# A change to a kernel

A Trainium2 kernel in raw Bass. Each change is traced through the code before it is run; then its result is given, and at the end why.

## The inputs

From the reference program:

~~~python
kernel_name = 'mk_macaron_d1_jaxref_r8_92c561'
_drawn_inputs = setup_inputs
def setup_inputs(seed: int=0):
    np.random.seed(seed)
    _w = jnp.asarray
    def _L0_attn_setup():
        import jax, jax.numpy as jnp
        import numpy as np
        B, L, D_INNER, N_STATE, DT_RANK = (2, 128, 256, 16, 64)
        key = jax.random.key(seed)
        k0, k1, k2, k3 = jax.random.split(key, 4)
        x = jax.random.normal(k0, (B, L, D_INNER), dtype=jnp.float32)
        W_x = jax.random.normal(k1, (DT_RANK + 2 * N_STATE, D_INNER), dtype=jnp.float32) * 0.02
        W_dt = jax.random.uniform(k2, (D_INNER, DT_RANK), minval=-0.1, maxval=0.1, dtype=jnp.float32)
        inv_dt_min = float(np.log(np.expm1(0.001)))
        inv_dt_max = float(np.log(np.expm1(0.1)))
        b_dt = jax.random.uniform(k3, (D_INNER,), minval=inv_dt_min, maxval=inv_dt_max, dtype=jnp.float32)
        A_log = jnp.log(jnp.broadcast_to(jnp.arange(1, N_STATE + 1, dtype=jnp.float32), (D_INNER, N_STATE)))
        D = jnp.ones((D_INNER,), dtype=jnp.float32)
        return {'x': x, 'W_x': W_x, 'W_dt': W_dt, 'b_dt': b_dt, 'A_log': A_log, 'D': D}
    _L0_attn_in = _L0_attn_setup()
    def _L0_ffn_setup():
        import jax, jax.numpy as jnp
        import numpy as np
        SEQ, BS, D, F, E = (128, 2, 256, 256, 8)
        key = jax.random.key(seed)
        ks = jax.random.split(key, 8)
        s = 0.02
        return {'hidden_states': jax.random.normal(ks[0], (SEQ, BS, D), jnp.float32), 'router_w': jax.random.normal(ks[1], (D, E), jnp.float32) * s, 'gate_w': jax.random.normal(ks[2], (E, D, F), jnp.float32) * s, 'up_w': jax.random.normal(ks[3], (E, D, F), jnp.float32) * s, 'down_w': jax.random.normal(ks[4], (E, F, D), jnp.float32) * s, 'shared_gate_w': jax.random.normal(ks[5], (D, F), jnp.float32) * s, 'shared_up_w': jax.random.normal(ks[6], (D, F), jnp.float32) * s, 'shared_down_w': jax.random.normal(ks[7], (F, D), jnp.float32) * s}
    _L0_ffn_in = _L0_ffn_setup()
    _d = {'L0_attn_x': _L0_attn_in['x'], 'L0_attn_W_x': _L0_attn_in['W_x'], 'L0_attn_W_dt': _L0_attn_in['W_dt'], 'L0_attn_b_dt': _L0_attn_in['b_dt'], 'L0_attn_A_log': _L0_attn_in['A_log'], 'L0_attn_D': _L0_attn_in['D'], 'L0_ffn_router_w': _L0_ffn_in['router_w'], 'L0_ffn_gate_w': _L0_ffn_in['gate_w'], 'L0_ffn_up_w': _L0_ffn_in['up_w'], 'L0_ffn_down_w': _L0_ffn_in['down_w'], 'L0_ffn_shared_gate_w': _L0_ffn_in['shared_gate_w'], 'L0_ffn_shared_up_w': _L0_ffn_in['shared_up_w'], 'L0_ffn_shared_down_w': _L0_ffn_in['shared_down_w']}
    _x0 = _d['L0_attn_x']
    _d['L0_attn_x'] = jax.random.normal(jax.random.fold_in(jax.random.key(seed), 1), (4, 512, 256), dtype=_x0.dtype)
    del _x0
    return _d
def setup_inputs(seed=0):
    import zlib
    import numpy as np
    out = dict(_drawn_inputs(seed))
    spreads = {'L0_attn_D': (1.0, 0.2)}
    factors = {'L0_attn_W_x': 4.722,
     'L0_attn_W_dt': 8.0,
     'L0_attn_b_dt': 7.197,
     'L0_attn_A_log': 6.79,
     'L0_ffn_router_w': 8.0,
     'L0_ffn_gate_w': 8.0,
     'L0_ffn_up_w': 8.0,
     'L0_ffn_down_w': 8.0,
     'L0_ffn_shared_gate_w': 4.54,
     'L0_ffn_shared_up_w': 4.483,
     'L0_ffn_shared_down_w': 4.482}
    for name, (base, spread) in spreads.items():
        noise = np.random.default_rng([zlib.crc32(name.encode()), seed]).standard_normal(out[name].shape)
        drawn = base * np.exp(spread * noise) if base else spread * noise
        out[name] = jnp.asarray(drawn.astype(out[name].dtype))
    for name, factor in factors.items():
        out[name] = (out[name] * factor).astype(out[name].dtype)
    return out
~~~

## The kernel

This version passes the check below. Parts that the changes do not touch are left out, as marked.

~~~python
from contextlib import ExitStack
import concourse.bass as bass
from concourse import mybir
ALU = mybir.AluOpType
ACT = mybir.ActivationFunctionType
AX = mybir.AxisListType
F32 = mybir.dt.float32
BF16 = mybir.dt.bfloat16
I32 = mybir.dt.int32
U32 = mybir.dt.uint32
P = 128
LN_EPS = 1e-5
def macaron_kernel(nc, x, w_xT, w_dtT, b_dt, a_log, d_skip, router_w, gate_w, up_w, down_w,
                   sh_gate_w, sh_up_w, sh_down_w, out):
    BATCH, L, D = x.shape
    E, _, F = gate_w.shape
    R = w_dtT.shape[0]
    N = a_log.shape[1]
    KC = D // P
    LT = L // P
    GT = BATCH * LT
    TOK = GT * P
    RUNS = 2
    NR = GT + E - 1
    WIDE = (D, 2 * D)
    XR = 7
    AHEAD = 3
    RING = 4
    TURNS = 3
    STATES = BATCH * N
    DIAGONAL = (2, 5, 6, 7)
    BY_DVE = (((2, 2, LT, 1, 1, LT, LT, LT, 0, 0, 0, 1, 0, 0, 0, 0),) + ((1, 1, LT, 0, 0, LT, LT, LT, 0, 0, 0, 1, 0, 0, 0, 0),) * 2
              + ((1, 1, 2, 1, 1, 1, 1, 0, 1, 1, 1, 0, 1, 1, 1, 1),))
    ROUTES = (2, 8, 13)
    SINGLE = ((5, 7, 8, 9), (4, 5, 6, 7))
    DRAINS = (10, 16, 19)
    SHARED = E
    assert D == F == KC * P and L == 512 and GT == 16 and E == 8 and NR == 23 and N == 16
    x_rows = x.rearrange("b l d -> (b l) d").rearrange("(t p) d -> p t d", p=P)
    rows = [nc.dram_tensor(f"rows{r}", [TOK, WIDE[r]], F32, kind="Internal").ap() for r in range(RUNS)]
    row_tiles = [t.rearrange("(t p) w -> p t w", p=P) for t in rows]
    pairs = rows[1].rearrange("t (h d) -> (t h) d", h=2)
    token_out = nc.dram_tensor("token_out", [TOK, D], F32, kind="Internal").ap()
    c_dram = nc.dram_tensor("c_dram", [BATCH, N, L], F32, kind="Internal").ap()
    out_flat = out.rearrange("b l d -> (b l) d")
    token_out_tiles = token_out.rearrange("(t p) d -> p t d", p=P)
    with ExitStack() as ctx:
        def sb(name, shape, dt=F32):
            return ctx.enter_context(nc.sbuf_tensor(name, shape, dt))
        def sem(name):
            return ctx.enter_context(nc.semaphore(name))
# ... lines 52 to 67 left out
        before = sb("before", [P, P], BF16)
# ... lines 69 to 128 left out
        pair = [ctx.enter_context(nc.psum_tensor(f"bank{2 * i}", [P, 2, 512], F32)) for i in range(4)]
        bank = [pair[i // 2][:, i % 2, :] for i in range(8)]
        H = bank[0:2]
        T, Y = bank[2], bank[3]
        YA = bank[6:8]
        YS = bank[4:6]
        DBX = (pair[0], pair[2])
        YR = (Y, YS[0])
        SEQ = [b[:, 0:2 * NR].rearrange("p (c j) -> p c j", c=2) for b in (YA[0], T)]
        B_T = Y[:, 0:BATCH * LT * N].rearrange("p (b i n) -> p b i n", b=BATCH, i=LT)
        LG = [b.rearrange("p (i e) -> p i e", e=E) for b in (YS[0][:, 0:GT * E], Y[:, 256:256 + GT * E])]
        RANKS = (YS[1][:, 0:E * GT], Y[:, 0:E * GT])
        COUNTS = (YS[1][:, E * GT:2 * E * GT], Y[:, E * GT:2 * E * GT])
# ... lines 142 to 174 left out
        c_in = [sem(f"c_in{u}") for u in range(RING)]
        sc_da, sc_act, sc_dve, sc_dbx, sc_h, sc_g, sc_tp, sc_x = (
            sem(f"sc_{s}") for s in ("da", "act", "dve", "dbx", "h", "g", "tp", "x"))
        sc_last = sem("sc_last")
        def pj_bank(b, k):
            return H[k] if b == 0 else T
        def rest_bank(b, k):
            return YA[k] if b == 0 else T
        def turn_bank(c, q):
            return ((T, Y), (T, Y if q < 2 else T), (T, T))[c][q % 2]
        def shared_banks(r, b, fo):
            return (H[0], H[1]) if fo == 0 else (YS[0], YS[1]) if r == 1 else (YA[0], YA[1]) if b in (0, 3) else (T, Y)
        def hidden_rows(r, b):
            return sg_h if (r, b) == (0, 3) else sh_h[:, b % 2]
        def shared_out(r, q):
            return YA[q % 2] if r == 1 or q // 2 == 1 else YS[q % 2]
        def states_by(engine, s):
            return sum(engine in (("dve",) if v else ()) + (("act",) if v < LT else ()) for v in sum(BY_DVE, ())[0:s])
        def by_diagonal(s):
            return s // N < BATCH - 1 and s % N in DIAGONAL
        def half(h):
            return slice(h * L // 2, (h + 1) * L // 2)
        def last_one(s):
            return s == STATES - 1
        def seq(b):
            return slice((b % 2) * L, (b % 2 + 1) * L)
        block = ctx.enter_context(nc.Block())
        def uses(u):
            return len(range(u, NR, 4))
        def xr_uses(u):
            return len(range(u, NR, XR))
        @block.sync
        def _(sp):
            def rows_of(b):
                return slice(b * LT, (b + 1) * LT)
# ... lines 210 to 227 left out
            def xn_rows(r):
                for b in range(BATCH):
                    if b < BATCH - 1:
                        sp.wait_ge(rt_act, (GT - LT) * r + LT * (b + 1))
                    else:
                        sp.wait_ge(rt_pool, LT * (r + 1))
                    sp.dma_start(row_tiles[r][:, rows_of(b), 0:D], xn[:, rows_of(b), :]).then_inc(xn_out, 16)
            def rest_rows(b):
                sp.wait_ge(sh_x, GT // 2 + LT // 2 * (b + 1))
                sp.dma_start(row_tiles[1][:, rows_of(b), D:], x_sb[:, rows_of(b), :]).then_inc(rest_out, 16)
            def rows_out(b):
                sp.wait_ge(pj_copy, b + 1)
                sp.dma_start(c_dram[b], proj[R + N:]).then_inc(c_rows, 16)
            def c_load(s):
                if s % N == 0:
                    sp.wait_ge(c_rows, 16 * (s // N + 1))
                if s >= RING:
                    sp.wait_ge(sc_g, s - RING + 1)
                sp.dma_start(c_sb[:, s % RING, :], c_dram[s // N, s % N:s % N + 1, :].to_broadcast([P, L])).then_inc(c_in[s % RING], 16)
# ... lines 247 to 265 left out
        def _(pool):
            chain = [0]
            def link(ins):
                chain[0] += 1
                ins.then_inc(pool_chain, 1)
                pool.wait_ge(pool_chain, chain[0])
# ... lines 272 to 289 left out
            def rstd_of(c, b):
                tiles = slice(b * LT, (b + 1) * LT)
                pool.wait_ge(ln_stats, BATCH * c + b + 1)
                link(nc.gpsimd.tensor_scalar(var_eps[:, tiles], mv[:, tiles, 1], 1.0, LN_EPS, ALU.mult, ALU.add))
                nc.gpsimd.tensor_tensor(rstd[:, tiles], var_eps[:, tiles], neg_half[:], ALU.pow).then_inc(ln_rstd, 1)
            def normalise(c, b, only=None):
                pool.wait_ge(ln_rstd, BATCH * c + b + 1)
                for i in range(LT * b, LT * (b + 1)) if only is None else (LT * b + only,):
                    nc.gpsimd.tensor_scalar(xn[:, i], x_sb[:, i, :], mv[:, i, 0:1], rstd[:, i:i + 1],
                                            ALU.subtract, ALU.mult).then_inc(ln_xn, 1)
            def experts(r):
# ... lines 301 to 307 left out
                def gather_half(j, h, done):
                    nc.gpsimd.indirect_dma_start(
                        out=xr[:, j, h * D:(h + 1) * D], out_offset=None, in_=pairs,
                        in_offset=bass.IndirectOffsetOnAxis(ap=row_pair[:, h, j:j + 1], axis=0),
                        bounds_check=2 * TOK - 1, oob_is_err=False).then_inc(done[j], 16)
# ... lines 313 to 315 left out
                if r == 0:
# ... lines 317 to 319 left out
                    for j in range(XR):
                        gather(j)
                else:
                    pool.wait_ge(rt_pair, 1)
                    pool.wait_ge(xn_out, 16 * BATCH * 2)
# ... lines 325 to 343 left out
            def combine(b):
                if b == 1:
                    pool.wait_ge(sh_x, LT)
                pool.wait_ge(back_in[b], 16)
                tiles = slice(LT * b, LT * (b + 1))
                nc.gpsimd.tensor_tensor(x_sb[:, tiles], xn[:, tiles], x_sb[:, tiles], ALU.add).then_inc(back_x[b], 1)
            def scan(b):
                for n in range(N):
# ... lines 352 to 362 left out
                    if b == 0 and n in SINGLE[0]:
                        normalise(1, BATCH - 1, SINGLE[0].index(n))
                    if b > 0 and n == (3 if b < BATCH - 1 else 2):
                        rstd_of(2, b - 1)
                    if 0 < b < BATCH - 1 and n in SINGLE[1]:
# ... lines 368 to 388 left out
        def _(act):
            def ln_copy(c, q):
                act.wait_ge(ln_tp, (GT // 2) * c + q + 1)
                src = turn_bank(c, q).rearrange("p (i k t) -> p i k t", i=2, k=KC)
                dst = xnT[:, :, 2 * q * P:(2 * q + 2) * P].rearrange("p k (i t) -> p i k t", i=2)
                nc.scalar.activation(dst, src, ACT.Copy).then_inc(ln_xnT, 1)
            def ln_copies(c, b):
                for q in range(2 * b, 2 * b + 2):
                    ln_copy(c, q)
# ... lines 398 to 410 left out
                def tanh(j):
                    act.wait_ge(ff_gu, NR * r + j + 1)
                    if r > 0 or j >= 2:
                        act.wait_ge(ff_mul, NR * r + j - 1)
                    nc.scalar.activation(th[:, j % 2], H[j % 2][:, 0:F], ACT.Tanh, scale=0.5).then_inc(ff_tanh, 1)
                def copy(j):
                    act.wait_ge(ff_tp, NR * r + j + 1)
                    nc.scalar.activation(tt[:, j % 2, 0:KC], T[:, 0:KC * P].rearrange("p (a t) -> p a t", t=P),
                                         ACT.Copy).then_inc(ff_tpc, 1)
# ... lines 420 to 430 left out
            def scale(r, b):
                act.wait_ge(rt_score, r + 1)
                for i in range(LT * b, LT * (b + 1)):
                    nc.scalar.activation(xn[:, i], xn[:, i], ACT.Copy, scale=score[:, 2, i:i + 1]).then_inc(rt_act, 1)
            def route(r):
                act.wait_ge(rt_top, r + 1)
                nc.scalar.activation(score[:, 0], top[:], ACT.Exp, scale=-1.0).then_inc(rt_exp, 1)
            def project_copy(b):
                act.wait_ge(pj_all, b + 1)
                if b > 0:
                    act.wait_ge(c_rows, 16 * b)
                    act.wait_ge(pj_bt, b)
                nc.scalar.activation(proj, pj_bank(b, 0)[0:R + 2 * N, :], ACT.Copy).then_inc(pj_copy, 1)
            def project_abs(b, k):
                act.wait_ge(pj_z, KC * b + k + 1)
                if b > 0:
                    act.wait_ge(pj_rest, KC * b)
                nc.scalar.activation(w_exp[:, k], pj_bank(b, k), ACT.Abs, bias=b_sb[:, k:k + 1]).then_inc(pj_abs, 1)
                if b > 0:
                    nc.scalar.activation(dt_sb[:, k, seq(b)], pj_bank(b, k), ACT.Relu, bias=b_sb[:, k:k + 1]).then_inc(pj_max, 1)
            def project_exp(b):
                act.wait_ge(pj_abs, KC * (b + 1))
                nc.scalar.activation(w_exp[:], w_exp[:], ACT.Exp, scale=-1.0).then_inc(pj_exp, 1)
            def project_ln(b):
                act.wait_ge(pj_exp, b + 2)
                act.wait_ge(pj_sum, KC * b)
                nc.scalar.activation(log_w, w_exp[:], ACT.Ln, bias=1.0).then_inc(pj_ln, 1)
            def first_exp(k):
                act.wait_ge(pj_abs, k + 1)
                nc.scalar.activation(w_exp[:, k], w_exp[:, k], ACT.Exp, scale=-1.0).then_inc(pj_exp, 1)
            def first_ln(h):
                act.wait_ge(pj_exp, KC)
                nc.scalar.activation(log_w[:, :, half(h)], w_exp[:, :, half(h)], ACT.Ln, bias=1.0).then_inc(pj_ln, 1)
            def first_relu(h):
                for k in range(KC):
                    step = nc.scalar.activation(dt_sb[:, k, half(h)], pj_bank(0, k)[:, half(h)], ACT.Relu, bias=b_sb[:, k:k + 1])
                step.then_inc(pj_max, 1)
            def decay(s):
                if s >= RING:
                    act.wait_ge(sc_h, s - RING + 1)
                for k in range(KC):
                    nc.scalar.activation(da[:, s % RING, k, 1:L], dt_sb[:, k, seq(s // N)][:, 1:L], ACT.Exp,
                                         scale=a_neg[:, k, s % N:s % N + 1]).then_inc(sc_da, 1)
            def outer(s):
                b, n = divmod(s, N)
                mine = LT - BY_DVE[b][n]
                if mine == 0:
                    return
                if s >= TURNS:
                    act.wait_ge(sc_dbx, s - TURNS + 1)
                act.wait_ge(pj_btc, b + 1)
                act.wait_ge(pj_dtx, 2 * b + (mine + 1) // 2)
                for i in range(mine):
                    step = nc.scalar.activation(dbx_t[:, s % TURNS, i, :], dtx_t[:, b % 2, i, :], ACT.Copy, scale=b_t[:, b, i, n:n + 1])
                step.then_inc(sc_act, 1)
            def ahead(s):
                if s % N == 0:
                    act.wait_ge(pj_dt, KC * (s // N + 1))
                decay(s)
                outer(s)
            def scan(b):
                more = b + 1 < BATCH
                for n in range(N):
                    if N * b + n + AHEAD < STATES:
                        ahead(N * b + n + AHEAD)
                    if b == 0 and n == 0:
                        ln_copy(1, 5)
                    if more and (b, n) in ((0, 1), (2, 0)):
                        project_copy(b + 1)
                    halves = (3, 5) if b == 0 else (1, 2)
                    if more and n in halves:
                        project_abs(b + 1, halves.index(n))
                    if more and n == halves[1] + 1:
                        project_exp(b + 1)
                    if more and n == halves[1] + 2:
                        project_ln(b + 1)
                    if b == 0 and n == 15:
                        project_copy(2)
                    if b == 1 and n in (13, 14):
                        ln_copy(1, n - 7)
                    if b == 2 and n >= 13:
                        ln_copy(2, n - 13)
                    if b == 3 and n == 0:
                        ln_copy(2, 3)
                    if b == 3 and n in (10, 11):
                        ln_copy(2, n - 6)
            ln_copies(0, 0)
            shared_tanh(0, 0, 0)
            for b in range(1, BATCH):
                ln_copies(0, b)
            route(0)
            scale(0, 0)
            shared_tanh(0, 0, 1)
            scale(0, 1)
            scale(0, 2)
            for fo in range(KC):
                shared_tanh(0, 1, fo)
            routed(0)
            act.wait_ge(a_log_in, 16)
            nc.scalar.activation(a_exp[:], a_in[:], ACT.Exp).then_inc(a_ready, 1)
            act.wait_ge(a_ready, 1)
            nc.scalar.activation(a_neg[:], a_exp[:], ACT.Copy, scale=-1.0).then_inc(a_ready, 1)
            for fo in range(KC):
                shared_tanh(0, 2, fo)
            for fo in range(KC):
                shared_tanh(0, 3, fo)
            ln_copies(1, 0)
            project_copy(0)
            for k in range(KC):
                project_abs(0, k)
                first_exp(k)
            for h in range(2):
                first_ln(h)
            for h in range(2):
                first_relu(h)
            nc.scalar.preload_act_table_set("exp_and_others")
            act.wait_ge(a_ready, 2)
            for s in range(AHEAD):
                ahead(s)
                ln_copy(1, s + 2)
            for b in range(BATCH):
                scan(b)
            for fo in range(KC):
                shared_tanh(1, 0, fo)
            shared_tanh(1, 1, 0)
            ln_copies(2, BATCH - 1)
            route(1)
            shared_tanh(1, 1, 1)
            for b in range(BATCH - 1):
                scale(1, b)
                shared_tanh(1, 2 + b // KC, b % KC)
            shared_tanh(1, 3, 1)
            routed(1)
        @block.tensor
        def _(pe):
            def ln_transposes(c, q):
                pe.wait_ge(ln_xn, GT * c + 2 * q + 2)
                if c == 2:
                    pe.wait_ge(ln_xnT, (GT // 2) * c + q)
                    pe.wait_ge(pj_dtx, 2 * BATCH)
                elif c == 1:
                    if q == 0:
                        pe.wait_ge(sh_hidden, 6)
                    if q == 6:
                        pe.wait_ge(pj_dtx, 2 * 3)
                    if q >= 2:
# ... lines 577 to 585 left out
            def ln_batch(c, b):
                for q in range(2 * b, 2 * b + 2):
                    ln_transposes(c, q)
            def route(r, b):
                c = 2 * r
                if r == 1:
                    pe.wait_ge(sc_dve, states_by("dve", min(N * (BATCH - 1) + (ROUTES + (N,))[b] + 3, STATES)))
                pe.wait_ge(ln_xnT, (GT // 2) * c + 2 * b + 2)
                for i in range(LT * b, LT * (b + 1)):
                    for k in range(KC):
                        last = nc.tensor.matmul(LG[r][:, i, :], xnT[:, k, i * P:(i + 1) * P], w_rt[:, k, :],
                                                start=(k == 0), stop=(k == KC - 1))
                last.then_inc(rt_logits, 1)
            def count(r):
                pe.wait_ge(rt_onehot, r + 1)
                flat = onehot[:].rearrange("p e i -> p (e i)")
                nc.tensor.matmul(RANKS[r], before[:], flat, start=True, stop=True)
                nc.tensor.matmul(COUNTS[r], ones[:], flat, start=True, stop=True).then_inc(rt_count, 1)
            def sequence(r):
                for i in range(GT):
                    if i % (GT // 2) == 0:
                        pe.wait_ge(rt_place, 2 * r + 1 + i // (GT // 2))
                    last = nc.tensor.matmul(SEQ[r].rearrange("p c j -> p (c j)"), of_place[:, i, :], ids[:, i].rearrange("p c j -> p (c j)"),
                                            start=(i == 0), stop=(i == GT - 1))
                last.then_inc(rt_seq, 1)
            def shared_down(r, b, halves=(0, 1)):
                pe.wait_ge(sh_hidden, 2 * (BATCH * r + b + 1))
                if (r, b) == (0, 0):
                    pe.wait_ge(shared_dn_in, 16)
                    pe.wait_ge(rt_read, 1)
                if (r, b) == (0, 1):
                    pe.wait_ge(rt_ids, 1)
                if (r, b) == (0, 2):
                    pe.wait_ge(ff_yc, NR)
                if (r, b) == (1, 0):
                    pe.wait_ge(sc_x, KC * BATCH)
                for q in (2 * b + h for h in halves):
                    if q >= (2, 4)[r == 0]:
                        pe.wait_ge(sh_x, (GT // 2) * r + q - 1)
                    for i in range(2):
                        for k in range(KC):
                            t = (2 * q + i) % LT
                            last = nc.tensor.matmul(shared_out(r, q)[:, i * D:(i + 1) * D], hidden_rows(r, b)[:, k, t * P:(t + 1) * P],
                                                    w_dn[:, k, SHARED, :], start=(k == 0), stop=(k == KC - 1))
                    last.then_inc(sh_y, 1)
            def shared_gate_up(r, b, fo, parts=(0, 1)):
                if (r, b) == (1, 0):
                    pe.wait_ge(sc_h, STATES - 1 + fo)
                elif b > 0 and (r, b, fo) not in ((0, 1, 1), (0, 3, 1)):
                    pe.wait_ge(sh_hidden, 2 * (BATCH * r + b - 1) + fo + 1)
                if (r, b, fo) == (0, 2, 0):
                    pe.wait_ge(ff_hidden, NR)
                elif (r, b, fo) == (0, 2, 1):
                    pe.wait_ge(ff_yc, NR)
                elif (r, b, fo) == (0, 3, 1):
                    pe.wait_ge(rt_ids, 1)
                pe.wait_ge(ln_xnT, (GT // 2) * 2 * r + 2 * b + 2)
                for part in parts:
                    for k in range(KC):
                        last = nc.tensor.matmul(shared_banks(r, b, fo)[part], w_gu[:, k, SHARED, part * F + fo * P:part * F + (fo + 1) * P],
                                                xnT[:, k, b * L:(b + 1) * L], start=(k == 0), stop=(k == KC - 1))
                if 1 in parts:
                    last.then_inc(sh_gu, 1)
            def routed(r):
                def turn(j):
                    u = j % XR
                    pe.wait_ge(ff_in[u], 16 * (xr_uses(u) * r + j // XR + 1))
                    if j >= 1:
                        pe.wait_ge(ff_tpc, NR * r + j)
                    for k in range(KC):
                        last = nc.tensor.transpose(T[:, k * P:(k + 1) * P], xr[:, u, k * P:(k + 1) * P], ident[:])
                    last.then_inc(ff_tp, 1)
                def gate_up(j):
                    pe.wait_ge(ff_wact, NR * r + j + 1)
                    pe.wait_ge(ff_wdve, NR * r + j + 1)
                    pe.wait_ge(ff_tpc, NR * r + j + 1)
                    if j >= 2:
                        pe.wait_ge(ff_hidden, NR * r + j - 1)
                    for f in range(2 * KC):
                        for k in range(KC):
                            last = nc.tensor.matmul(H[j % 2][:, f * P:(f + 1) * P], w_of[:, j % 2, k, f * P:(f + 1) * P],
                                                    tt[:, j % 2, k], start=(k == 0), stop=(k == KC - 1))
                    last.then_inc(ff_gu, 1)
                def down(j):
                    e = pe.value_load(expert[0:1, j:j + 1], min_val=0, max_val=E - 1)
                    pe.wait_ge(ff_hidden, NR * r + j + 1)
                    if j >= 2:
                        pe.wait_ge(ff_yc, NR * r + j - 1)
                    elif j == 1:
                        pe.wait_ge(sh_x, (1, GT)[r])
                    for k in range(KC):
                        last = nc.tensor.matmul(YR[j % 2][:, 0:D], h_sb[:, j % 2, k * P:(k + 1) * P], w_dn[:, k, bass.ds(e, 1), :].squeeze(1),
                                                start=(k == 0), stop=(k == KC - 1))
                    last.then_inc(ff_y, 1)
                pe.wait_ge(rt_expert, r + 1)
                if r == 0:
                    pe.wait_ge(experts_in, 16 * 3 * KC)
                shared_down(r, (1, BATCH - 1)[r], (0,))
                turn(0)
                shared_down(r, (1, BATCH - 1)[r], (1,))
                gate_up(0)
                turn(1)
                turn(2)
                for j in range(1, NR):
                    gate_up(j)
                    if j + 2 < NR:
                        turn(j + 2)
                    down(j - 1)
                down(NR - 1)
            def project(b):
                lo = b * L
                pe.wait_ge(ln_xnT, GT // 2 + 2 * b + 2)
                if b == 0:
                    pe.wait_ge(sh_hidden, 7)
                if b > 0:
                    pe.wait_ge(ln_xnT, (GT // 2 + 6, GT // 2 + 6, GT)[b - 1])
                    pe.wait_ge(pj_dtx, 2 * b)
                for k in range(KC):
                    mm = nc.tensor.matmul(pj_bank(b, 0)[0:R + 2 * N, :], w_x[:, k, :], xnT[:, k, lo:lo + L], start=(k == 0), stop=(k == KC - 1))
                mm.then_inc(pj_all, 1)
            def project_bt(b):
                pe.wait_ge(pj_copy, b + 1)
                if b == 0:
                    pe.wait_ge(sh_hidden, 6)
                else:
                    pe.wait_ge(sc_dve, states_by("dve", N * (b - 1) + (5 if b == 1 else 4) + 3))
                for i in range(LT):
                    mm = nc.tensor.transpose(B_T[:, b, i, :], proj[R:R + N, i * P:(i + 1) * P], ident[R:R + N, R:R + N])
                mm.then_inc(pj_bt, 1)
            def project_z(b, k):
                pe.wait_ge(pj_copy, b + 1)
                if b > 0 and k > 0:
                    pe.wait_ge(pj_max, KC * b + k)
                nc.tensor.matmul(pj_bank(b, k), w_dt[:, k * P:(k + 1) * P], proj[0:R], start=True, stop=True).then_inc(pj_z, 1)
            def turn_dt(b, h):
                if b == 0:
                    pe.wait_ge(pj_dt, h + 1)
                    pe.wait_ge(pj_max, KC)
                else:
                    pe.wait_ge(pj_dt, KC * (b + 1))
                if b > 0 and h > 0:
                    pe.wait_ge(pj_dtx, 2 * b + h)
                dst = H[h] if b == 0 else T
                for i in range(2):
                    for k in range(KC):
                        lo = (b % 2) * L + (2 * h + i) * P
                        mm = nc.tensor.transpose(dst[:, (i * KC + k) * P:(i * KC + k + 1) * P], dt_sb[:, k, lo:lo + P], ident[:])
                mm.then_inc(pj_tp, 1)
            def turn_dbx(s):
                if s >= 2:
                    pe.wait_ge(sc_h, s - 1)
                elif s == 1:
                    pe.wait_ge(sh_x, GT // 2)
                else:
                    pe.wait_ge(pj_dtx, 2)
                pe.wait_ge(sc_act, states_by("act", s + 1))
                pe.wait_ge(sc_dve, states_by("dve", s + 1))
                if by_diagonal(s):
                    pe.wait_ge(pj_dtx, 2 * (s // N + 1))
                for k in range(KC):
                    for i in range(LT):
                        turned = DBX[s % 2][:, k, i * P:(i + 1) * P]
                        if by_diagonal(s):
                            mm = nc.tensor.matmul(turned, dtx_t[:, (s // N) % 2, i, k * P:(k + 1) * P], dbx_t[:, s % TURNS, i, 0:P],
                                                  start=True, stop=True)
                        else:
                            mm = nc.tensor.transpose(turned, dbx_t[:, s % TURNS, i, k * P:(k + 1) * P], ident[:])
                mm.then_inc(sc_dbx, 1)
            def add(s):
                if s == 0:
                    pe.wait_ge(pj_dt, KC)
                elif s % N == 0:
                    pe.wait_ge(sc_x, KC * (s // N))
                if not last_one(s):
                    pe.wait_ge(sc_g, s + 1)
                for k in range(KC):
                    if last_one(s):
                        pe.wait_ge(sc_last, k + 1)
                    products = last if last_one(s) else gs[:, s % 2]
                    for i in range(LT):
                        mm = nc.tensor.matmul(YA[k][:, i * P:(i + 1) * P], products[:, k, i * P:(i + 1) * P], ident[:],
                                              start=(s % N == 0 and i == 0), stop=(s % N == N - 1), is_transpose=True, skip_group_check=True)
                mm.then_inc(sc_tp, 1)
            def skip(b):
                lo = b * L
                if b == 0:
                    pe.wait_ge(consts, 1 + KC)
                for k in range(KC):
                    for i in range(LT):
                        nc.tensor.matmul(YA[k][:, i * P:(i + 1) * P], xnT[:, k, lo + i * P:lo + (i + 1) * P], d_diag[:, k, :],
                                         start=False, stop=False, skip_group_check=True)
            def scan(b):
                more = b + 1 < BATCH
                for n in range(N):
                    s = N * b + n
                    if more and n == (5 if b == 0 else 4):
                        project_bt(b + 1)
                    if not more and n in ROUTES:
                        route(1, ROUTES.index(n))
                    if s + 2 < STATES:
                        turn_dbx(s + 2)
                    if s == 0:
                        ln_transposes(1, 5)
                    if last_one(s):
                        shared_gate_up(1, 0, 0)
                    if s > 0:
                        add(s - 1)
                    if s == 1:
                        project(1)
                    halves = (3, 5) if b == 0 else (0, 1)
                    if more and n in halves:
                        project_z(b + 1, halves.index(n))
                    if n == (7, 5, 5, 3)[b]:
                        skip(b)
                    turns = (11, 12) if b == 0 else (8, 10)
                    if more and n in turns:
                        turn_dt(b + 1, turns.index(n))
                    if b == 1 and n in (12, 13):
                        ln_transposes(1, n - 6)
                    if b == 2 and n >= 12:
                        ln_transposes(2, n - 12)
                    if b == 3 and n in (9, 10):
                        ln_transposes(2, n - 5)
                    if (b, n) in ((0, 14), (1, N - 1)):
                        project(b + 2)
            pe.wait_ge(consts, 1)
            for _ in range(14):
                nc.tensor.matmul(YA[1][:, 0:P], ident[:], ident[:], start=True, stop=True)
            pe.wait_ge(router_in, 16)
            ln_batch(0, 0)
            pe.wait_ge(shared_in, 16 * 2)
            shared_gate_up(0, 0, 0)
            ln_batch(0, 1)
            route(0, 0)
            ln_batch(0, 2)
            ln_batch(0, 3)
            route(0, 1)
            shared_gate_up(0, 0, 1, (0,))
            route(0, 2)
            shared_gate_up(0, 0, 1, (1,))
            route(0, 3)
            shared_gate_up(0, 1, 0, (0,))
            count(0)
            shared_gate_up(0, 1, 0, (1,))
            shared_gate_up(0, 1, 1)
            shared_down(0, 0, (0,))
            sequence(0)
            shared_down(0, 0, (1,))
            routed(0)
            for fo in range(KC):
                shared_gate_up(0, 2, fo)
            for fo in range(KC):
                shared_gate_up(0, 3, fo)
            ln_batch(1, 0)
            shared_down(0, 2, (0,))
            pe.wait_ge(small_in, 16 * 4)
            project(0)
            shared_down(0, 2, (1,))
            for k in range(KC):
                project_z(0, k)
            project_bt(0)
            shared_down(0, 3)
            for h in range(2):
                turn_dt(0, h)
            ln_transposes(1, 2)
            turn_dbx(0)
            ln_transposes(1, 3)
            turn_dbx(1)
            ln_transposes(1, 4)
            for b in range(BATCH):
                scan(b)
            add(STATES - 1)
            shared_gate_up(1, 0, 1)
            shared_gate_up(1, 1, 0)
            ln_transposes(2, 6)
            shared_down(1, 0, (0,))
            ln_transposes(2, 7)
            shared_down(1, 0, (1,))
            route(1, BATCH - 1)
            shared_gate_up(1, 1, 1)
            count(1)
            shared_gate_up(1, 2, 0)
            shared_down(1, 1)
            shared_gate_up(1, 2, 1)
            shared_gate_up(1, 3, 0)
            sequence(1)
            shared_gate_up(1, 3, 1)
            shared_down(1, 2)
            routed(1)
        @block.vector
        def _(dve):
            chain = [0]
            def link(ins):
                chain[0] += 1
                ins.then_inc(dve_chain, 1)
                dve.wait_ge(dve_chain, chain[0])
            def stats_of(c, b):
                for i in range(LT * b, LT * (b + 1)):
                    last = nc.vector.bn_stats(stats[:, i], x_sb[:, i, :])
                link(last)
                for i in range(LT * b, LT * (b + 1)):
                    last = nc.vector.bn_aggr(mv[:, i], stats[:, i])
                last.then_inc(ln_stats, 1)
            def normalise(c, b):
                dve.wait_ge(ln_stats, BATCH * c + b + 1)
                dve.wait_ge(ln_rstd, BATCH * c + b + 1)
                for i in range(LT * b, LT * (b + 1)):
                    nc.vector.tensor_scalar(xn[:, i], x_sb[:, i, :], mv[:, i, 0:1], rstd[:, i:i + 1],
                                            ALU.subtract, ALU.mult).then_inc(ln_xn, 1)
            def shared_hidden(r, b, fo):
                u = 2 * BATCH * r + 2 * b + fo
                dve.wait_ge(sh_tanh, u + 1)
                gate, up = shared_banks(r, b, fo)
                nc.vector.scalar_tensor_tensor(out=sh_q[:, fo], in0=sh_th[:, fo], scalar=1.0, in1=gate,
                                               op0=ALU.add, op1=ALU.mult).then_inc(sh_mul, 1)
                dve.wait_ge(sh_mul, u + 1)
                nc.vector.tensor_tensor(hidden_rows(r, b)[:, fo], sh_q[:, fo], up, ALU.mult).then_inc(sh_hidden, 1)
            def route(r):
                dve.wait_ge(rt_logits, BATCH * (r + 1))
                nc.vector.tensor_reduce(top[:], LG[r], AX.X, ALU.max).then_inc(rt_top, 1)
                dve.wait_ge(rt_top, r + 1)
                link(nc.vector.tensor_tensor(is_top[:], LG[r], top[:].unsqueeze(2).to_broadcast([P, GT, E]), ALU.is_equal))
                e_row = e_less[:].unsqueeze(1).to_broadcast([P, GT, E])
                link(nc.vector.tensor_tensor(cand[:], is_top[:], e_row, ALU.mult))
                link(nc.vector.tensor_reduce(first[:], cand[:], AX.X, ALU.min))
                nc.vector.tensor_tensor(onehot[:], e_less[:].unsqueeze(2).to_broadcast([P, E, GT]),
                                        first[:].unsqueeze(1).to_broadcast([P, E, GT]), ALU.is_equal).then_inc(rt_onehot, 1)
                if r == 1:
                    shared_result(1, 0)
                dve.wait_ge(rt_exp, r + 1)
                link(nc.vector.tensor_scalar(score[:, 1], score[:, 0], 1.0, None, ALU.add))
                nc.vector.reciprocal(score[:, 2], score[:, 1]).then_inc(rt_score, 1)
                if r == 1:
                    shared_hidden(1, 1, 1)
                dve.wait_ge(rt_count, r + 1)
                RANK, COUNT = (t[r].rearrange("p (e i) -> p e i", e=E) for t in (RANKS, COUNTS))
                flat = "p e i -> p (e i)"
                link(nc.vector.tensor_tensor_scan(upto[:].rearrange(flat), keep[:].rearrange(flat),
                                                  COUNT.rearrange(flat), 0.0, ALU.mult, ALU.add))
                nc.vector.tensor_tensor(slot_m[:, 0], upto[:], COUNT, ALU.subtract)
                link(nc.vector.tensor_tensor(over[:], upto[:, :, GT - 1:GT].to_broadcast([P, E, GT]),
                                             tile_first[:].unsqueeze(1).to_broadcast([P, E, GT]), ALU.is_gt))
                nc.vector.tensor_tensor(slot_m[:, 1], slot_m[:, 0], RANK, ALU.add).then_inc(rt_read, 1)
                link(nc.vector.tensor_reduce(n_tiles[:], over[:], AX.X, ALU.add))
                link(nc.vector.tensor_tensor_scan(tiles_upto[:], ones_e[:], n_tiles[:], 0.0, ALU.mult, ALU.add))
                link(nc.vector.tensor_tensor(start_e[:, 0], tiles_upto[:], n_tiles[:], ALU.subtract))
                link(nc.vector.tensor_scalar(start_e[:, 1], start_e[:, 0], float(P), None, ALU.mult))
                link(nc.vector.tensor_tensor(slot_m[:, 2], slot_m[:, 1], start_e[:, 1].unsqueeze(2).to_broadcast([P, E, GT]), ALU.add))
                link(nc.vector.tensor_tensor(slot_m[:, 3], slot_m[:, 2], onehot[:], ALU.mult))
                link(nc.vector.tensor_reduce(slot_f[:], slot_m[:, 3].rearrange("p e i -> p i e"), AX.X, ALU.add))
                shared_hidden(*((0, 0, 1), (1, 2, 0))[r])
                link(nc.vector.tensor_scalar(place[:, 0], slot_f[:], 1.0 / P, -(P / 2 - 0.5) / P, ALU.mult, ALU.add))
                link(nc.vector.tensor_scalar(place[:, 1], place[:, 0], 1.5 * 2.0 ** 23, -1.5 * 2.0 ** 23, ALU.add, ALU.add))
                link(nc.vector.scalar_tensor_tensor(out=place[:, 2], in0=place[:, 1], scalar=-float(P), in1=slot_f[:],
                                                    op0=ALU.mult, op1=ALU.add))
                link(nc.vector.tensor_tensor(here, tile_no[:].unsqueeze(1).to_broadcast([P, GT, NR]),
                                             place[:, 1].unsqueeze(2).to_broadcast([P, GT, NR]), ALU.is_equal))
                nc.vector.tensor_tensor(ids[:, :, 0], here, tile_one[:].unsqueeze(2).to_broadcast([P, GT, NR]), ALU.mult)
                nc.vector.tensor_scalar(ids[:, :, 1], here, part_no[:, 0:1], None, ALU.mult)
                for half in range(2):
                    some = slice(half * GT // 2, (half + 1) * GT // 2)
                    nc.vector.tensor_tensor(of_place[:, some], col_no[:].unsqueeze(1).to_broadcast([P, GT // 2, P]),
                                            place[:, 2, some].unsqueeze(2).to_broadcast([P, GT // 2, P]),
                                            ALU.is_equal).then_inc(rt_place, 1)
                link(nc.vector.tensor_tensor(past, tiles_upto[:].unsqueeze(1).to_broadcast([P, NR, E]),
                                             tile_no[:].unsqueeze(2).to_broadcast([P, NR, E]), ALU.is_le))
                link(nc.vector.tensor_reduce(expert_f[:], past, AX.X, ALU.add))
                nc.vector.tensor_scalar(expert[:], expert_f[:], float(E - 1), None, ALU.min).then_inc(rt_expert, 1)
            def row_ids(r):
# ... lines 955 to 962 left out
                nc.vector.tensor_tensor(row_token[:], row_f[:, 1], row_f[:, 0], ALU.add).then_inc(rt_ids, 1)
            def shared_result(r, b, halves=(0, 1)):
                if r == 0 and b >= 2:
                    dve.wait_ge(back_x[b], 1)
                for q in (2 * b + h for h in halves):
                    dve.wait_ge(sh_y, (GT // 2) * r + q + 1)
                    rows = x_sb[:, 2 * q:2 * q + 2]
# ... lines 970 to 977 left out
            def routed(r):
# ... lines 979 to 987 left out
                def result(j):
# ... lines 989 to 994 left out
                    if r == 0:
                        nc.vector.tensor_scalar(y_sb[:, u], YR[j % 2][:, 0:D], 0.25, None, ALU.mult).then_inc(ff_yc, 1)
                    else:
                        nc.vector.scalar_tensor_tensor(out=y_sb[:, u], in0=YR[j % 2][:, 0:D], scalar=0.25,
                                                       in1=xr[:, j % XR, D:], op0=ALU.mult, op1=ALU.add).then_inc(ff_yc, 1)
# ... lines 1000 to 1007 left out
            def combine(b):
                dve.wait_ge(sh_x, LT // 2 * (b + 1))
                dve.wait_ge(back_in[b], 16)
                tiles = slice(LT * b, LT * (b + 1))
                nc.vector.tensor_tensor(x_sb[:, tiles], xn[:, tiles], x_sb[:, tiles], ALU.add).then_inc(back_x[b], 1)
            def project_bt(b):
                dve.wait_ge(pj_bt, b + 1)
                nc.vector.tensor_copy(b_t[:, b], B_T[:, b]).then_inc(pj_btc, 1)
            def project_w(b, k):
                if b == 0:
                    dve.wait_ge(pj_exp, k + 1)
                elif k == 0:
                    dve.wait_ge(pj_exp, b + 2)
                    dve.wait_ge(pj_max, KC * (b + 1))
                else:
                    dve.wait_ge(pj_dt, KC * b + 1)
                nc.vector.tensor_scalar(rest_bank(b, k), w_exp[:, k], 1.0, -1.0, ALU.add, ALU.add).then_inc(pj_w, 1)
                dve.wait_ge(pj_w, KC * b + k + 1)
                nc.vector.tensor_tensor(rest_bank(b, k), w_exp[:, k], rest_bank(b, k), ALU.subtract).then_inc(pj_rest, 1)
            def project_dt(b, k):
                dve.wait_ge(pj_ln, b + 2)
                dve.wait_ge(pj_rest, KC * b + k + 1)
                nc.vector.tensor_tensor(pj_bank(b, k), log_w[:, k], pj_bank(b, k), ALU.add).then_inc(pj_sum, 1)
                dve.wait_ge(pj_sum, KC * b + k + 1)
                nc.vector.tensor_tensor(dt_sb[:, k, seq(b)], pj_bank(b, k), dt_sb[:, k, seq(b)], ALU.add).then_inc(pj_dt, 1)
            def first_dt():
                dve.wait_ge(pj_rest, KC)
                for h in range(2):
                    dve.wait_ge(pj_ln, h + 1)
                    part = pair[3][:, :, half(h)]
                    nc.vector.tensor_tensor(part, log_w[:, :, half(h)], part, ALU.add).then_inc(pj_sum, 1)
                for h in range(2):
                    dve.wait_ge(pj_sum, h + 1)
                    dve.wait_ge(pj_max, h + 1)
                    now = dt_sb[:, :, half(h)]
                    nc.vector.tensor_tensor(now, pair[3][:, :, half(h)], now, ALU.add).then_inc(pj_dt, 1)
            def project_dtx(b, h):
                dve.wait_ge(pj_tp, 2 * b + h + 1)
                src = (H[h] if b == 0 else T).rearrange("p (i d) -> p i d", i=2)
                nc.vector.tensor_tensor(dtx_t[:, b % 2, 2 * h:2 * h + 2, :], src, xn[:, LT * b + 2 * h:LT * b + 2 * h + 2, :],
                                        ALU.mult).then_inc(pj_dtx, 1)
            def outer(s):
                b, n = divmod(s, N)
                mine = BY_DVE[b][n]
                if mine == 0:
                    return
                if s >= TURNS:
                    dve.wait_ge(sc_dbx, s - TURNS + 1)
                if n == 0:
                    dve.wait_ge(pj_dtx, 2 * (b + 1))
                if b == BATCH - 1:
                    dve.wait_ge(rt_logits, BATCH + sum(p + 3 <= n for p in ROUTES))
                if by_diagonal(s):
                    nc.vector.tensor_tensor(dbx_t[:, s % TURNS, :, 0:P], ident[:].unsqueeze(1).to_broadcast([P, LT, P]),
                                            B_T[:, b, :, n:n + 1].to_broadcast([P, LT, P]), ALU.mult).then_inc(sc_dve, 1)
                else:
                    nc.vector.tensor_tensor(dbx_t[:, s % TURNS, LT - mine:, :], dtx_t[:, b % 2, LT - mine:, :],
                                            B_T[:, b, LT - mine:, n:n + 1].to_broadcast([P, mine, D]), ALU.mult).then_inc(sc_dve, 1)
            def scan(b):
                more = b + 1 < BATCH
                for n in range(N):
                    s = N * b + n
                    if s + 2 < STATES:
                        outer(s + 2)
                    dve.wait_ge(sc_dbx, s + 1)
                    dve.wait_ge(sc_da, KC * (s + 1))
                    if s >= RING:
                        dve.wait_ge(sc_g, s - RING + 1)
                    if s == 0:
                        dve.wait_ge(da_zero, 1)
                    flat = "p k t -> p (k t)"
                    nc.vector.tensor_tensor_scan(hs[:, s % RING].rearrange(flat), da[:, s % RING].rearrange(flat),
                                                 DBX[s % 2][:, :, :].rearrange(flat), 0.0, ALU.mult, ALU.add).then_inc(sc_h, 1)
                    if b == 0 and n == 3:
                        dve.wait_ge(sh_x, GT // 2)
                        stats_of(1, BATCH - 1)
                    if not more and n == 5:
                        normalise(2, b - 1)
                    if b > 0 and n == 1:
                        add_y(b - 1)
                    if b > 0 and n == 2:
                        dve.wait_ge(sc_x, KC * b)
                        stats_of(2, b - 1)
                    if more and n == (5 if b == 0 else 4):
                        project_bt(b + 1)
                    sums = (9, 10) if b == 0 else (6, 8)
                    if more and n in sums:
                        project_dt(b + 1, sums.index(n))
                    rests = (8, 9) if b == 0 else (5, 7)
                    if more and n in rests:
                        project_w(b + 1, rests.index(n))
                    products = (12, 13) if b == 0 else (10, 12)
                    if more and n in products:
                        project_dtx(b + 1, products.index(n))
            def last_product():
                dve.wait_ge(sc_h, STATES)
                dve.wait_ge(c_in[(STATES - 1) % RING], 16 * ((STATES - 1) // RING + 1))
                dve.wait_ge(sc_dbx, STATES)
                for k in range(KC):
                    nc.vector.tensor_tensor(last[:, k], hs[:, (STATES - 1) % RING, k], c_sb[:, (STATES - 1) % RING],
                                            ALU.mult).then_inc(sc_last, 1)
            def add_y(b):
                dve.wait_ge(sc_tp, N * (b + 1))
                for k in range(KC):
                    rows = x_sb[:, b * LT:(b + 1) * LT, k * P:(k + 1) * P]
                    nc.vector.tensor_tensor(rows, rows, YA[k].rearrange("p (i d) -> p i d", i=LT), ALU.add).then_inc(sc_x, 1)
            for b in range(BATCH):
                dve.wait_ge(x_in[b], 16)
                stats_of(0, b)
                if b > 0:
                    normalise(0, b - 1)
            normalise(0, BATCH - 1)
            shared_hidden(0, 0, 0)
            dve.wait_ge(consts, 1)
            route(0)
            row_ids(0)
            for fo in range(KC):
                shared_hidden(0, 1, fo)
            dve.wait_ge(experts_in, 16 * 3 * KC)
            weights(0, 0)
            shared_result(0, 0)
            shared_result(0, 1)
            routed(0)
            dve.wait_ge(small_in, 16 * 4)
            shared_hidden(0, 2, 0)
            combine(0)
            dve.wait_ge(back_x[0], 1)
            stats_of(1, 0)
            shared_hidden(0, 2, 1)
            normalise(1, 0)
            for fo in range(KC):
                shared_hidden(0, 3, fo)
            dve.wait_ge(back_x[1], 1)
            stats_of(1, 1)
            shared_result(0, 2)
            dve.wait_ge(sh_x, LT // 2 * 3)
            stats_of(1, 2)
            project_bt(0)
            for k in range(KC):
                project_w(0, k)
            first_dt()
            shared_result(0, 3, (0,))
            for h in range(2):
                project_dtx(0, h)
            outer(0)
            shared_result(0, 3, (1,))
            outer(1)
            for b in range(BATCH):
                scan(b)
            last_product()
            add_y(BATCH - 1)
            dve.wait_ge(sc_x, KC * BATCH)
            stats_of(2, BATCH - 1)
            shared_hidden(1, 0, 0)
            normalise(2, BATCH - 1)
            shared_hidden(1, 0, 1)
            shared_hidden(1, 1, 0)
            route(1)
            shared_hidden(1, 2, 1)
            shared_result(1, 1)
            row_ids(1)
            shared_hidden(1, 3, 0)
            weights(1, 0)
# ... lines 1171 to 1174 left out
_NAMES = ['x', 'W_x', 'W_dt', 'b_dt', 'A_log', 'D', 'router_w', 'gate_w', 'up_w', 'down_w',
          'shared_gate_w', 'shared_up_w', 'shared_down_w']
def kernel(**inputs):
# ... lines 1178 to 1182 left out
    for name in _NAMES:
# ... lines 1184 to 1191 left out
        args.append(nc.dram_tensor("in_" + name, a.shape, mybir.dt.from_np(a.dtype), kind="ExternalInput").ap())
    shape = np.asarray(inputs["L0_attn_x"]).shape
    out = nc.dram_tensor("out", shape, F32, kind="ExternalOutput").ap()
# ... lines 1195 to 1198 left out
~~~

## The check

Each version is built for the chip and then run in the instruction-level simulator with its race detector on. The run must end, and the outputs must be finite and agree with the reference within bounds. A version can fail by a data race, a semaphore race, a deadlock, NaN or inf, wrong values, a read of memory that it has not written, or a refusal by the build. The simulator fills memory that was never written with NaN and refuses most reads of bytes that still belong to an earlier tile.

## Change 1, to the kernel above

~~~diff
--- before.py
+++ after.py
@@ -500,9 +500,9 @@
                     halves = (3, 5) if b == 0 else (1, 2)
                     if more and n in halves:
                         project_abs(b + 1, halves.index(n))
-                    if more and n == halves[1] + 1:
+                    if more and n == (halves[1] if b == 0 else halves[1] + 1):
                         project_exp(b + 1)
-                    if more and n == halves[1] + 2:
+                    if more and n == (halves[1] + 1 if b == 0 else halves[1] + 2):
                         project_ln(b + 1)
                     if b == 0 and n == 15:
                         project_copy(2)
@@ -797,7 +797,7 @@
                         project_z(b + 1, halves.index(n))
                     if n == (7, 5, 5, 3)[b]:
                         skip(b)
-                    turns = (11, 12) if b == 0 else (8, 10)
+                    turns = (10, 11) if b == 0 else (8, 10)
                     if more and n in turns:
                         turn_dt(b + 1, turns.index(n))
                     if b == 1 and n in (12, 13):
@@ -822,11 +822,10 @@
             route(0, 1)
             shared_gate_up(0, 0, 1, (0,))
             route(0, 2)
+            route(0, 3)
             shared_gate_up(0, 0, 1, (1,))
-            route(0, 3)
-            shared_gate_up(0, 1, 0, (0,))
             count(0)
-            shared_gate_up(0, 1, 0, (1,))
+            shared_gate_up(0, 1, 0)
             shared_gate_up(0, 1, 1)
             shared_down(0, 0, (0,))
             sequence(0)
@@ -1088,7 +1087,7 @@
                     if b > 0 and n == 2:
                         dve.wait_ge(sc_x, KC * b)
                         stats_of(2, b - 1)
-                    if more and n == (5 if b == 0 else 4):
+                    if more and n == (6 if b == 0 else 5):
                         project_bt(b + 1)
                     sums = (9, 10) if b == 0 else (6, 8)
                     if more and n in sums:
@@ -1096,7 +1095,7 @@
                     rests = (8, 9) if b == 0 else (5, 7)
                     if more and n in rests:
                         project_w(b + 1, rests.index(n))
-                    products = (12, 13) if b == 0 else (10, 12)
+                    products = (11, 12) if b == 0 else (10, 12)
                     if more and n in products:
                         project_dtx(b + 1, products.index(n))
             def last_product():
~~~

### Trace

1. The diff, hunk by hunk.
 - ACT `scan`: for b=0, `project_exp(1)` moves from n=6 to n=5 and `project_ln(1)` from n=7 to n=6. Touches `w_exp`, `log_w`, `pj_exp`, `pj_ln`.
 - PE `scan`: for b=0, `turn_dt(1, h)` moves from n=11,12 to n=10,11. Touches T (bank 2), `dt_sb`, `pj_tp`.
 - PE prologue: `route(0,3)` moves ahead of part 1 of `shared_gate_up(0,0,1)`, and `count(0)` ahead of all of `shared_gate_up(0,1,0)`. Touches banks 4, 5, 7, 0, 1.
 - DVE `scan`: `project_bt(b+1)` moves from n=5 to 6 (b=0) and from n=4 to 5 (b=1,2). Reads Y (bank 3), writes `b_t`; touches `pj_bt`, `pj_btc`.
 - DVE `scan`: for b=0, `project_dtx(1, h)` moves from n=12,13 to n=11,12. Touches T, `dtx_t[:,1]`, `pj_dtx`.

2. ACT hunk. At n=5 the order becomes `project_abs(1,1)`, then `project_exp(1)`. The exp does `act.wait_ge(pj_abs, KC * (b + 1))`, which is 4, and both abs of block 1 precede it on ACT. `project_ln(1)` at n=6 waits `pj_exp` at 3 and `pj_sum` at 2; `first_dt` gives two `pj_sum` increments before the scan starts. DVE readers of the old `w_exp` finished before `pj_rest` 2, which `project_abs(1,·)` awaits. DVE's `project_w(1,0)` at n=8 still waits `pj_exp` 3 and `pj_max` 4. The storage behind `log_w` is left out; its printed waits are unchanged.

3. PE turns. Can PE at n=10 stall for ever? `turn_dt(1,0)` waits `pj_dt` 4, given by `project_dt(1,1)` at DVE n=10. DVE reaches it after `sc_dbx` 11, which is `turn_dbx(10)`, issued at PE n=8. Then DVE n=11 needs `sc_dbx` 12 (PE n=9), runs its scan, and `project_dtx(1,0)` waits `pj_tp` 3 from PE n=10. PE n=11 runs `turn_dbx(13)`, needing `sc_h` 12 and `outer(13)`, both issued before that dtx. `turn_dt(1,1)` waits `pj_dtx` 3, met at DVE n=11. DVE n=12 needs `sc_dbx` 13 from PE n=10, then `pj_tp` 4 from PE n=11. No cycle forms.

4. T and `dtx_t` under the same move. The second `turn_dt` overwrites T only after `pj_dtx` 3. `project(2)` at n=14 waits `pj_dtx` 4. Slot `dtx_t[:,1]` has no earlier reader in this scan, and ACT's `outer(16)` waits `pj_dtx` 4. This pair of moves is consistent.

5. PE prologue. LG[0] is bank 4, RANKS[0] and COUNTS[0] are bank 5, `shared_gate_up(0,0,1)` writes banks 6 and 7, and `shared_gate_up(0,1,0)` writes banks 0 and 1. `route(0,3)` waits `ln_xnT` 8, after `ln_batch(0,3)`. `count(0)` waits `rt_onehot` 1; DVE's `route(0)` needs `rt_logits` 4, all issued by then. The `exp` wait on DVE comes from ACT `route(0)`, fed by `rt_top`. `shared_hidden(0,0,1)` needs gate part 1, issued before `count(0)`. `shared_gate_up(0,1,0)` waits `sh_hidden` 1, produced before DVE's `route(0)`. DVE reading bank 4 while PE writes bank 7 or 5 is a pair of different banks. The order holds.

6. DVE `project_bt`, block 0. The PE side is unchanged: at n=5, `project_bt(1)` waits `sc_dve` at `states_by("dve", 8)`, so `outer(0)` to `outer(7)` are finished. It then writes `B_T[:,1]` in Y. DVE's `outer` reads `B_T[:, b]`, the same bank. DVE previously blocked on `pj_bt` at its own n=5, before `outer(8)`. Now `outer(8)` at DVE n=6 comes ahead of the block. Does it read Y? `BY_DVE[0][8]` is 0, so it returns at `if mine == 0`. `outer(9)` and `outer(10)` also return, and `outer(11)` is issued at n=9, after the block at n=6. Block 0 is safe because of that zero.

7. DVE `project_bt`, block 1. PE at n=4 (s=20) runs `project_bt(2)`, which waits `states_by("dve", N*(2-1) + 4 + 3)`, i.e. states 0 to 22. `outer(22)` is issued at DVE n=4. In the old code, DVE then ran scan 20 and waited `pj_bt` 3, so `outer(23)` at n=5 followed PE's transposes. In the new code, DVE runs scan 20, goes to n=5 and issues `outer(23)` first; only later in that trip does it reach `dve.wait_ge(pj_bt, b + 1)`.
 `BY_DVE[1]` is (1,1,4,0,0,4,4,4,0,...), so n=7 gives 4 and `outer(23)` does run. State 23 is diagonal (b=1, n=7), so it reads `B_T[:, 1, :, 7:8]` straight from Y.

8. Is there another edge from PE's `project_bt(2)` to `outer(23)`? The waits of `outer(23)` are `sc_dbx` at 23-3+1 = 21, met by `turn_dbx(20)`, issued at PE n=2. The `pj_dtx` wait applies only at n=0 and the `rt_logits` wait only at b=3. Earlier on DVE, scan 20 waits `sc_dbx` 21, `sc_da` 42 and `sc_g` 17. None comes from PE at n=4. `turn_dbx(22)`, which follows the transposes on PE, gives `sc_dbx` 23, first awaited by scan 22. In the other direction, PE's wait covers `outer(22)` but not `outer(23)`. Nothing orders the two.

9. Are they on the same bank and quadrants? B_T is `Y[:, 0:256]`: block 1 holds columns 64 to 127, block 2 holds 128 to 191. The bytes are disjoint, but both lie in bank 3. The PE transposes and the DVE read each span all 128 partitions. The Trainium skill's PSUM page says that TensorE writing and VectorE reading one bank × quadrant at once collide even at disjoint columns, and that protection must be by bank.

10. Can they meet in time? PE at n=4 comes after `add(18)` at n=3, which waits `sc_g` 19, while DVE needs only `sc_g` 17 for scan 20. A PE held by `sc_g` can therefore transpose during `outer(23)`. With prompt products the transposes would fall under scan 20, so actual overlap depends on timing, though the missing order does not.

11. Block 2 repeats the fault. `project_bt(3)` waits states 0 to 38, and `outer(39)` with `BY_DVE[2][7]` = 4 is issued at DVE n=5, ahead of `pj_bt` 4. For `b_t` itself, ACT still waits `pj_btc`, so its values stay right. No cycle appears there, since PE at n=4 needs only `outer(22)`.

12. Weighing. The ACT, prologue and `turn_dt`/`project_dtx` moves close. The late DVE `project_bt` removes the only edge that kept `outer(23)` and `outer(39)` off bank 3 while PE writes it. The forecast is an unordered PSUM bank access, first at b=1, n=5. The remaining doubt is whether the detector flags disjoint columns of a bank without overlap in time.

Verdict before the run: it fails with a data race (chance of passing: 13 in 100).

### Result

The version failed with a data race.

~~~text
PsumBankConflict: PSUM bank conflict (core 0): PE WRITE(bank2) and the earlier DVE READ(bank2) both use PSUM bank 3, partitions 0-31, and nothing orders them: the earlier instruction is DVE instruction #302 and engine PE is only synchronized with DVE instructions through #300.
Prior Instruction I-7598 : DVE TensorTensor wait:S[sc_dbx]>=21 out=[dt.float32@dbx_t_set+2048:[[3072, 128], [256, 4], [1, 128]]] in=[dt.float32@ident_set:[[128, 128], [0, 4], [1, 128]], dt.float32@bank2_set+583:[[1024, 128], [16, 4], [0, 128]]] op=AluOpType.mult  update:S[sc_dve]++1
Current Instruction I-4455 :  PE Matmult wait:S[sc_dve]>=14 out=[dt.float32@bank2_set+640:[[1024, 128], [1, 16]]] in=[dt.float32@ident_set+8256:[[128, 16], [1, 16]], dt.float32@th_set+32768:[[512, 16], [1, 128]]] start_tensor_calc=True stop_tensor_calc=True is_transpose=True tile_size=(32, 128) tile_position=(64, 0) 
~~~

## Trying a fix

Step 7 found this fault: DVE #302, reading `bank2_set+583` (512 + 64 + 7), is `outer(23)`; the PE transpose at +640 is block 2's, waiting only for `sc_dve` 14. Step 11's `outer(39)` is the twin. PE's wait must include both; the late copy can stay.

~~~diff
--- before.py
+++ after.py
@@ -709,5 +709,5 @@
                     pe.wait_ge(sh_hidden, 6)
                 else:
-                    pe.wait_ge(sc_dve, states_by("dve", N * (b - 1) + (5 if b == 1 else 4) + 3))
+                    pe.wait_ge(sc_dve, states_by("dve", N * (b - 1) + 5 + 3))
                 for i in range(LT):
                     mm = nc.tensor.transpose(B_T[:, b, i, :], proj[R:R + N, i * P:(i + 1) * P], ident[R:R + N, R:R + N])
~~~

The waits for blocks 2 and 3 become `sc_dve` 15 and 22, covering `outer(23)` and `outer(39)`; block 1 keeps its count. The risk is a deadlock, but these outers need only `sc_dbx` 21 and 37, given before PE's n=4, and scans 20 and 36 need `sc_g` 17 and 33. DVE blocks on `pj_bt` only afterwards, and `outer(24)` and `outer(40)` return. A later hidden fault remains possible. Chance of passing: 92 in 100.

The patched version passed the check.

The passing run also covers the second site, at `outer(39)`; the patched version was not run on a chip. The patch cures the fault and keeps every line of change 1. It gives up an overlap: the transposes of `project_bt(2)` and `project_bt(3)`, and the PE work queued behind them, now wait until `outer(23)` and `outer(39)` are done. The printed code shows no other place to mend. No run tested the change's hunks one by one.

## Why change 1 failed

The deciding rule comes from the Trainium skill's PSUM page: two engines may not use one PSUM bank × quadrant unordered, even at disjoint columns.

In the passing kernel DVE ran `project_bt(b + 1)` at n=4 for blocks 1 and 2. Its `dve.wait_ge(pj_bt, b + 1)` held back every `outer` from n=5 on until PE's transposes were done, so PE's count could stop one state earlier.

On a chip (not run) the skill page describes `PSUM_COLLISION` and wrong read data if the accesses overlap. Nothing in the code of the failing version prevents that overlap.

The trace in hindsight. Steps 7 and 8 decided it, and step 9's reading of disjoint columns in one bank holds.

Step 11 has one slip: for block 2, "PE at n=4 needs only `outer(22)`" should say `outer(38)`, since that wait spans 39 states. Its no-cycle conclusion survives. Step 3 has a smaller one: DVE issues nothing for `outer(13)`, because `BY_DVE[0][13]` is 0. The products for state 13 come from ACT at its n=10, behind `sc_dbx` 11, so no cycle forms there either. Step 11's second site, `outer(39)`, is real by the code; the failing run stopped before it.

The result settles step 12's doubt: the checker objects to a missing order at disjoint columns. The patched version keeps the moves of steps 2 to 5, which supports their closing. The cause does not rest on left-out lines, though step 2 could not see the storage behind `log_w` and step 5 could not see `shared_tanh`.

To carry over. When a wait is moved later on one engine, list the accesses it used to precede and look for another edge for each. In PSUM, compare them by bank and quadrant, not by column, and recount the other engine's wait threshold for every block.
